# Two cross-attention and feed-forward layers, the second with position-routed tile weights

A Trainium2 kernel in Tile, and a series of changes to it. Each change is traced through the code, then its result is given.

The `step` loop runs four chunks of 512 tokens through `attention0`, `ffn0`, `attention1` and `to_slots`, each one step behind the one before, in seven steps. TensorE writes the four banks of tag `bank` and the two double-bank `sc` tiles; ScalarE and VectorE empty them into SBUF, and GpSimd does elementwise work and the indirect DMAs. In step 1 `choices` assigns each of 1,024 positions to one of eight tiles and gives it a row of a 1,920-row table, in which each block of 128 rows belongs to one tile. `to_slots` scatters tokens into `slots[e]`, and `block` loads 128 rows, multiplies them by the weights of their tile and scatters them to `out` through `pos`. The scheduler derives waits from tile accesses, but not between scatters of one group, whose dependencies `declare_no_dep` removes because "no row is written twice".

## The inputs

The reference program's inputs, by name, type and shape:

~~~text
x: float32 [2, 1024, 256]
ctx_768: float32 [2, 77, 192]
L0_xattn_w_q: float32 [256, 256]
L0_xattn_b_q: float32 [256]
L0_xattn_w_k: float32 [192, 256]
L0_xattn_b_k: float32 [256]
L0_xattn_w_v: float32 [192, 256]
L0_xattn_b_v: float32 [256]
L0_xattn_w_o: float32 [256, 256]
L0_xattn_b_o: float32 [256]
L0_ffn_router_w: float32 [8, 256]
L0_ffn_router_b: float32 [8]
L0_ffn_w1: float32 [8, 256, 1024]
L0_ffn_b1: float32 [8, 1024]
L0_ffn_w2: float32 [8, 1024, 256]
L0_ffn_b2: float32 [8, 256]
L0_ffn_gamma: float32 [256]
L0_ffn_beta: float32 [256]
L1_xattn_ln1_g: float32 [256]
L1_xattn_ln1_b: float32 [256]
L1_xattn_ln2_g: float32 [192]
L1_xattn_ln2_b: float32 [192]
L1_xattn_Wq: float32 [256, 256]
L1_xattn_bq: float32 [256]
L1_xattn_Wk: float32 [192, 256]
L1_xattn_bk: float32 [256]
L1_xattn_Wv: float32 [192, 256]
L1_xattn_bv: float32 [256]
L1_xattn_Wo: float32 [256, 256]
L1_xattn_bo: float32 [256]
L1_ffn_tile_sigs: float32 [8, 32]
L1_ffn_W: float32 [8, 256, 256]
L1_ffn_b: float32 [8, 256]
~~~

## The kernel

This version passes the check below.

~~~python
import math
from contextlib import ExitStack
import concourse.bass as bass
import concourse.tile as tile
from concourse import mybir
from concourse._compat import with_exitstack
from concourse.masks import make_identity, make_upper_triangular
F32 = mybir.dt.float32
I32 = mybir.dt.int32
AF = mybir.ActivationFunctionType
ALU = mybir.AluOpType
AX = mybir.AxisListType
PSUM = bass.MemoryType.PSUM
P = 128
B, S, D = 2, 1024, 256
L, DC = 77, 192
H, HD = 16, 16
F = 1024
NT, NP = 8, 32
NS = S // P
NB = NS + NT - 1
CH = 512
NI = CH // P
NC = B * S // CH
KC = D // P
CK = DC // 2
EPS = 1e-5
C_BQ, C_BK, C_B1, C_G1, C_BE1, C_BQ1, C_BK1, C_BV1, C_G2, C_BE2, C_MASK, C_RANK, C_STEP, C_AHEAD, C_BLOCK, C_PART, N_COL = (
    0, 2, 4, 12, 14, 16, 18, 20, 22, 24, 26, 30, 38, 46, 110, 125, 126,
)
R_BO, R_B2, R_GAMMA, R_BETA, R_BO1, R_BV, N_ROW = range(7)
@with_exitstack
def tile_blocks(ctx: ExitStack, tc: tile.TileContext, a: dict, out: bass.AP):
    nc = tc.nc
    const = ctx.enter_context(tc.tile_pool(name="const", bufs=1))
    work = ctx.enter_context(tc.tile_pool(name="work", bufs=2))
    ps1 = ctx.enter_context(tc.tile_pool(name="ps1", bufs=4, space=PSUM))
    ps2 = ctx.enter_context(tc.tile_pool(name="ps2", bufs=2, space=PSUM))
    dram = ctx.enter_context(tc.tile_pool(name="dram", bufs=1, space=bass.MemoryType.DRAM))
    slots = [dram.tile([NB * P, 2 * D], F32, name=f"slots_{e}") for e in range(B)]
    def bank(name):
        return ps1.tile([P, 512], F32, tag="bank", name=name)
    def load(name, shape, src, eng=nc.sync, tag=None, bufs=None):
        if tag is None:
            t = const.tile(shape, F32, tag=name, name=name)
        else:
            t = work.tile(shape, F32, tag=tag, name=name, bufs=bufs)
        eng.dma_start(t, src)
        return t
    def rows_of(w):
        return w.rearrange("(k p) n -> p k n", p=P)
    cx = load("cx", [L, B, DC], a["ctx"].rearrange("b l d -> l b d"))
    x_in = a["x"].rearrange("b s d -> (b s) d").rearrange("(c i p) d -> c p i d", p=P, i=NI)
    xs = [load("x_0", [P, NI, D], x_in[0], nc.scalar)]
    cols = load("cols", [P, N_COL], a["cols"])
    wk = load(
        "wk", [CK, 2, D], a["wk"].rearrange("(k p) n -> p k n", p=CK), tag="blk", bufs=4
    )
    wv = load(
        "wv", [CK, 2, D], a["wv"].rearrange("(k p) n -> p k n", p=CK), tag="blk", bufs=4
    )
    rows = load("rows", [P, N_ROW, D], a["rows"].partition_broadcast(P), nc.gpsimd)
    wq = load("wq", [P, KC, D], rows_of(a["wq"]), nc.scalar)
    wo = load("wo", [P, KC, D], rows_of(a["wo"]))
    xs.append(load("x_1", [P, NI, D], x_in[1]))
    w1 = load("w1", [P, KC, F], rows_of(a["w1"][0]))
    w2 = load("w2", [P, F // P, D], rows_of(a["w2"][0]))
    xs += [load(f"x_{c}", [P, NI, D], x_in[c]) for c in range(2, NC)]
    wk1 = load(
        "wk1", [CK, 2, D], a["wk1"].rearrange("(k p) n -> p k n", p=CK), tag="both", bufs=5
    )
    wv1 = load(
        "wv1", [CK, 2, D], a["wv1"].rearrange("(k p) n -> p k n", p=CK), tag="both", bufs=5
    )
    wqT = load("wqT", [P, KC, D], rows_of(a["wqT"]), tag="both", bufs=5)
    wo1 = load("wo1", [P, KC, D], rows_of(a["wo1"]), tag="both", bufs=5)
    sigT = load("sigT", [NP, NT], a["sigT"])
    peT = load("peT", [NP, S], a["peT"], tag="xn", bufs=3)
    def col(i, p=P):
        return cols[:p, i : i + 1]
    ident = const.tile([P, P], F32, tag="ident", name="ident")
    make_identity(nc, ident)
    mhalf = const.tile([P, NI], F32, tag="mhalf", name="mhalf")
    nc.gpsimd.memset(mhalf, -0.5)
    ones = const.tile([P, P], F32, tag="ones", name="ones")
    nc.gpsimd.memset(ones, 1.0)
    below = const.tile([P, P], F32, tag="below", name="below")
    make_upper_triangular(nc, below, val=1.0, diag=False)
    groups = {}
    def scatter(to, index, rows_in, group, last):
        i = nc.gpsimd.indirect_dma_start(
            out=to, out_offset=bass.IndirectOffsetOnAxis(ap=index, axis=0),
            in_=rows_in, in_offset=None, bounds_check=last, oob_is_err=False,
        )
        for other in groups.setdefault(group, []):
            tc.declare_no_dep(i.ins, other, reason="no row is written twice")
        groups[group].append(i.ins)
    def normed(x, n, d, name, p=P, twice=False, out=None):
        st = work.tile([P, NI, nc.vector.BN_STATS_DIM], F32, tag="st", name=f"st_{name}")
        mv = work.tile([P, NI, nc.vector.BN_AGGR_DIM], F32, tag="mv", name=f"mv_{name}")
        rs = work.tile([P, NI], F32, tag="rs", name=f"rs_{name}")
        for i in range(n):
            nc.vector.bn_stats(st[:p, i, :], x[:p, i, :])
            nc.vector.bn_aggr(mv[:p, i, :], st[:p, i, :])
        nc.vector.tensor_scalar(
            rs[:p, :n], mv[:p, :n, 1],
            1.0 + EPS if twice else 1.0, EPS * EPS if twice else EPS, ALU.mult, ALU.add,
        )
        nc.gpsimd.tensor_tensor(rs[:p, :n], rs[:p, :n], mhalf[:p, :n], ALU.pow)
        y = None
        if out is None:
            y = work.tile([P, NI, D], F32, tag="xn", name=f"n_{name}", bufs=3)
            out = [y[:p, i, :d] for i in range(n)]
        for i in range(n):
            nc.vector.tensor_scalar(
                out[i], x[:p, i, :], mv[:p, i, 0:1], rs[:p, i : i + 1],
                ALU.subtract, ALU.mult,
            )
        return y
    def transposed(x, name):
        y = work.tile([P, KC, CH], F32, tag="xT", name=f"xT_{name}")
        for k in range(KC):
            ps = bank(f"ps_xT_{name}_{k}")
            for i in range(NI):
                nc.tensor.transpose(
                    ps[:, i * P : (i + 1) * P], x[:, i, k * P : (k + 1) * P], ident
                )
            nc.scalar.copy(y[:, k, :], ps)
        return y
    def context_T(x, name, g=None, b=None):
        y = const.tile([CK, 2, B * L], F32, tag=name, name=name)
        ps = bank(f"ps_{name}").rearrange("p (k n) -> p k n", k=2)
        for k in range(2):
            for e in range(B):
                nc.tensor.transpose(
                    ps[:CK, k, e * L : (e + 1) * L],
                    x[:L, e, k * CK : (k + 1) * CK],
                    ident[:L, :L],
                )
        for k in range(2):
            if g is None:
                nc.vector.tensor_copy(y[:, k, :], ps[:CK, k, : B * L])
            else:
                nc.vector.tensor_scalar(
                    y[:, k, :], ps[:CK, k, : B * L], col(g + k, CK), col(b + k, CK),
                    ALU.mult, ALU.add,
                )
        return y
    def projected_T(w, xT, name):
        ps = bank(f"ps_{name}").rearrange("p (g n) -> p g n", g=2)
        for g in range(KC):
            for k in range(2):
                nc.tensor.matmul(
                    ps[:, g, : B * L], w[:, k, g * P : (g + 1) * P], xT[:, k, :],
                    start=k == 0, stop=k == 1,
                )
        return ps
    cxT = context_T(cx, "cxT")
    ps = projected_T(wk, cxT, "k")
    kbd = const.tile([P, B, KC, 4, L], F32, tag="kbd", name="kbd")
    for g in range(KC):
        for h in range(4):
            nc.vector.tensor_scalar(
                kbd[:, :, g, h, :],
                ps[:, g, : B * L].rearrange("p (b l) -> p b l", b=B),
                col(C_BK + g), col(C_MASK + h), ALU.add, ALU.mult,
            )
    vz = const.tile([L, B, H // 2, 2, 2, HD], F32, tag="vz", name="vz")
    nc.gpsimd.memset(vz, 0.0)
    for e in range(B):
        ps = bank(f"ps_v_{e}")
        for k in range(2):
            nc.tensor.matmul(
                ps[:L, :D], cxT[:, k, e * L : (e + 1) * L], wv[:, k, :],
                start=k == 0, stop=k == 1,
            )
        for h in range(2):
            nc.vector.tensor_tensor(
                vz[:, e, :, h, h, :],
                ps[:L, :D].rearrange("p (m h d) -> p m h d", h=2, d=HD)[:, :, h, :],
                rows[:L, R_BV, :].rearrange("p (m h d) -> p m h d", h=2, d=HD)[:, :, h, :],
                ALU.add,
            )
    def second_context():
        n2 = normed(cx, B, DC, "cx", p=L)
        x2T = context_T(n2, "x2T", C_G2, C_BE2)
        kT = work.tile([P, KC, B * L], F32, tag="hT", name="kT", bufs=10)
        vT = work.tile([P, KC, B * L], F32, tag="hT", name="vT", bufs=10)
        for y, w, bias in ((kT, wk1, C_BK1), (vT, wv1, C_BV1)):
            ps = projected_T(w, x2T, f"c{bias}")
            for g in range(KC):
                nc.vector.tensor_scalar(
                    y[:, g, :], ps[:, g, : B * L], col(bias + g), None, ALU.add
                )
        wqk = work.tile([P, KC, B * L], F32, tag="hT", name="wqk", bufs=10)
        wqkg = const.tile([P, KC, B * L], F32, tag="wqkg", name="wqkg")
        ps = bank("ps_wqk").rearrange("p (g n) -> p g n", g=2)
        for g in range(KC):
            for k in range(KC):
                nc.tensor.matmul(
                    ps[:, g, : B * L], wqT[:, k, g * P : (g + 1) * P], kT[:, k, :],
                    start=k == 0, stop=k == KC - 1,
                )
        for g in range(KC):
            nc.vector.tensor_copy(wqk[:, g, :], ps[:, g, : B * L])
            nc.vector.tensor_scalar(
                wqkg[:, g, :], ps[:, g, : B * L], col(C_G1 + g), None, ALU.mult
            )
        ps = bank("ps_row")
        for k in range(KC):
            nc.tensor.matmul(ps[:1, : B * L], col(C_BQ1 + k), kT[:, k, :], start=k == 0, stop=False)
        for k in range(KC):
            nc.tensor.matmul(
                ps[:1, : B * L], col(C_BE1 + k), wqk[:, k, :], start=False, stop=k == KC - 1
            )
        row = const.tile([1, B * L], F32, tag="row", name="row")
        nc.vector.tensor_copy(row, ps[:1, : B * L])
        vo = const.tile([L, B, D], F32, tag="vo", name="vo")
        ps = bank("ps_vo").rearrange("p (b n) -> p b n", b=B)
        for e in range(B):
            for k in range(KC):
                nc.tensor.matmul(
                    ps[:L, e, :], vT[:, k, e * L : (e + 1) * L], wo1[:, k, :],
                    start=k == 0, stop=k == KC - 1,
                )
        nc.vector.tensor_copy(vo, ps[:L])
        return wqkg, row, vo
    def choices():
        neg = const.tile([NP, NT], F32, tag="neg", name="neg")
        sign = const.tile([NP, NT], F32, tag="sign", name="sign")
        nc.vector.tensor_scalar(neg, sigT, 0.0, None, ALU.is_lt)
        nc.vector.scalar_tensor_tensor(sign, sigT, 0.0, neg, ALU.is_gt, ALU.subtract)
        ps = bank("ps_choice")[:, : NS * NT].rearrange("p (s t) -> p s t", t=NT)
        for s in range(NS):
            nc.tensor.matmul(ps[:, s, :], peT[:, s * P : (s + 1) * P], sign, start=True, stop=True)
        top = const.tile([P, NS], F32, tag="top", name="top")
        first = const.tile([P, NS], F32, tag="first", name="first")
        hit = const.tile([P, NS, NT], F32, tag="hit", name="hit")
        oh = const.tile([P, NS, NT], F32, tag="oh", name="oh")
        nc.vector.tensor_reduce(top, ps, AX.X, ALU.max)
        nc.vector.tensor_tensor(
            hit, ps, top.unsqueeze(2).to_broadcast([P, NS, NT]), ALU.is_equal
        )
        rank = cols[:, C_RANK : C_RANK + NT].unsqueeze(1).to_broadcast([P, NS, NT])
        nc.vector.tensor_tensor(hit, hit, rank, ALU.mult)
        nc.vector.tensor_reduce(first, hit, AX.X, ALU.max)
        nc.vector.tensor_tensor(
            oh, hit, first.unsqueeze(2).to_broadcast([P, NS, NT]), ALU.is_equal
        )
        tid = const.tile([P, NS], I32, tag="tid", name="tid")
        nc.vector.tensor_scalar(tid, first, -1.0, float(NT), ALU.mult, ALU.add)
        bias = const.tile([P, NS, D], F32, tag="bias", name="bias")
        for s in range(NS):
            nc.gpsimd.indirect_dma_start(
                out=bias[:, s, :], out_offset=None, in_=a["b"],
                in_offset=bass.IndirectOffsetOnAxis(ap=tid[:, s : s + 1], axis=0),
            )
        ps = bank("ps_count")[:, : 2 * NS * NT].rearrange("p (a s t) -> p a s t", a=2, t=NT)
        for i, w in enumerate((ones, below)):
            nc.tensor.matmul(
                ps[:, i].rearrange("p s t -> p (s t)"), w, oh.rearrange("p s t -> p (s t)"),
                start=True, stop=True,
            )
        ahead = cols[:, C_AHEAD : C_AHEAD + NT * NT].rearrange("p (s r) -> p s r", s=NT)
        sums = const.tile([P, NS, NT, NS], F32, tag="sums", name="sums")
        before = const.tile([P, NS, NT], F32, tag="before", name="before")
        count = const.tile([P, NT], F32, tag="count", name="count")
        nc.vector.tensor_tensor(
            sums, ps[:, 0].rearrange("p r t -> p t r").unsqueeze(1).to_broadcast([P, NS, NT, NS]),
            ahead.unsqueeze(2).to_broadcast([P, NS, NT, NS]), ALU.mult,
        )
        nc.vector.tensor_reduce(before, sums, AX.X, ALU.add)
        nc.vector.tensor_reduce(count, ps[:, 0].rearrange("p s t -> p t s"), AX.X, ALU.add)
        steps = cols[:, C_STEP : C_STEP + NS].unsqueeze(1).to_broadcast([P, NT, NS])
        full = const.tile([P, NT, NS], F32, tag="full", name="full")
        blocks = const.tile([P, NT], F32, tag="blocks", name="blocks")
        nc.vector.tensor_tensor(
            full, count.unsqueeze(2).to_broadcast([P, NT, NS]), steps, ALU.is_gt
        )
        nc.vector.tensor_reduce(blocks, full, AX.X, ALU.add)
        upto = const.tile([P, NT, NT], F32, tag="upto", name="upto")
        begin = const.tile([P, NT], F32, tag="begin", name="begin")
        nc.vector.tensor_tensor(
            upto, blocks.unsqueeze(1).to_broadcast([P, NT, NT]), ahead, ALU.mult
        )
        nc.vector.tensor_reduce(begin, upto, AX.X, ALU.add)
        end = const.tile([P, NT], F32, tag="end", name="end")
        nc.vector.tensor_tensor(end, begin, blocks, ALU.add)
        nc.vector.tensor_scalar(begin, begin, float(P), None, ALU.mult)
        at = const.tile([P, NS, NT], F32, tag="at", name="at")
        slot = const.tile([P, NS], F32, tag="slot", name="slot")
        to = const.tile([P, NS], I32, tag="to", name="to")
        nc.vector.tensor_tensor(at, ps[:, 1], before, ALU.add)
        nc.vector.tensor_tensor(
            at, at, begin.unsqueeze(1).to_broadcast([P, NS, NT]), ALU.add
        )
        nc.vector.tensor_tensor(at, at, oh, ALU.mult)
        nc.vector.tensor_reduce(slot, at, AX.X, ALU.add)
        nc.vector.tensor_copy(to, slot)
        ids = const.tile([P, NS], I32, tag="ids", name="ids")
        nc.gpsimd.iota(ids, pattern=[[P, NS]], base=0, channel_multiplier=1)
        zero = work.tile([P, 2 * D], F32, tag="blk", name="zero", bufs=4)
        nc.gpsimd.memset(zero, 0.0)
        for e in range(B):
            nc.sync.dma_start(
                slots[e].rearrange("(j p) d -> p j d", p=P),
                zero.unsqueeze(1).to_broadcast([P, NB, 2 * D]),
            )
        fill = const.tile([P, NB], I32, tag="fill", name="fill")
        nc.gpsimd.memset(fill, B * S * 4)
        pos_d = dram.tile([NB * P, 1], I32, name="pos_d")
        nc.sync.dma_start(pos_d.rearrange("(p j) one -> p (j one)", j=NB), fill)
        for s in range(NS):
            scatter(pos_d, to[:, s : s + 1], ids[:, s : s + 1], "pos", NB * P - 1)
        pos = const.tile([P, B, NB], I32, tag="pos", name="pos")
        with nc.allow_non_contiguous_dma(reason="one position each"):
            nc.sync.dma_start(pos[:, 0, :], pos_d.rearrange("(j p) one -> p (j one)", p=P))
        for e in range(1, B):
            nc.vector.tensor_scalar(pos[:, e, :], pos[:, 0, :], float(e * S), None, ALU.add)
        past = const.tile([P, NB, NT], F32, tag="past", name="past")
        which = const.tile([P, NB], F32, tag="which", name="which")
        row = const.tile([P, NB], I32, tag="row_w", name="row_w")
        nc.vector.tensor_tensor(
            past, cols[:, C_BLOCK : C_BLOCK + NB].unsqueeze(2).to_broadcast([P, NB, NT]),
            end.unsqueeze(1).to_broadcast([P, NB, NT]), ALU.is_ge,
        )
        nc.vector.tensor_reduce(which, past, AX.X, ALU.add)
        nc.vector.tensor_scalar(which, which, float(NT - 1), float(P), ALU.min, ALU.mult)
        nc.vector.tensor_scalar(row, which, col(C_PART), None, ALU.add)
        wb = const.tile([P, NB, KC * D], F32, tag="wb", name="wb")
        for j in range(NB):
            nc.gpsimd.indirect_dma_start(
                out=wb[:, j, :], out_offset=None, in_=a["wrow"],
                in_offset=bass.IndirectOffsetOnAxis(ap=row[:, j : j + 1], axis=0),
            )
        return to, pos, bias, wb
    def with_row(y, x, r, op=ALU.add):
        nc.gpsimd.tensor_tensor(y, x, rows[:, r, :].unsqueeze(1).to_broadcast([P, NI, D]), op)
    def attention0(c, x):
        e = c * CH // S
        xT = transposed(normed(x, NI, D, f"a{c}"), f"a{c}")
        with_row(x, x, R_BO)
        qT = work.tile([P, KC, CH], F32, tag="qT", name=f"qT_{c}")
        for g in range(KC):
            ps = bank(f"ps_q_{c}_{g}")
            for k in range(KC):
                nc.tensor.matmul(
                    ps, wq[:, k, g * P : (g + 1) * P], xT[:, k, :],
                    start=k == 0, stop=k == KC - 1,
                )
            nc.scalar.activation(qT[:, g, :], ps, AF.Identity, bias=col(C_BQ + g))
        for i in range(NI):
            tok = slice(i * P, (i + 1) * P)
            pTs = []
            for g in range(KC):
                n = f"{c}_{i}_{g}"
                pT = work.tile([L, H // 2, P], F32, tag="pT", name=f"pT_{n}", bufs=3)
                pTs.append(pT)
                sc = ps2.tile([P, 2, 512], F32, tag="sc", name=f"sc_{n}")
                for j in range(2):
                    half = slice(j * 64, j * 64 + 64)
                    nc.tensor.matmul(
                        sc[:, j, : 4 * L],
                        qT[half, g, tok],
                        kbd[half, e, g].rearrange("p h l -> p (h l)"),
                        start=True, stop=True,
                    )
                scv = sc[:, :, : 4 * L].rearrange("p j (h l) -> p j h l", l=L)
                mx = work.tile([P, 2, 4], F32, tag="mx", name=f"mx_{n}")
                nc.vector.tensor_reduce(mx, scv, AX.X, ALU.max)
                pr = work.tile([P, 2, 4, L], F32, tag="pr", name=f"pr_{n}", bufs=3)
                nc.vector.tensor_tensor(
                    pr, scv, mx.unsqueeze(3).to_broadcast([P, 2, 4, L]), ALU.subtract
                )
                nc.scalar.activation(pr, pr, AF.Exp, scale=1.0 / math.sqrt(HD))
                sm = work.tile([P, 2, 4], F32, tag="sm", name=f"sm_{n}")
                nc.vector.tensor_reduce(sm, pr, AX.X, ALU.add)
                nc.vector.reciprocal(sm, sm)
                nc.gpsimd.tensor_tensor(
                    pr, pr, sm.unsqueeze(3).to_broadcast([P, 2, 4, L]), ALU.mult
                )
                for j in range(2):
                    ps = bank(f"ps_pT_{n}_{j}")
                    for h in range(4):
                        nc.tensor.transpose(ps[:L, h * P : (h + 1) * P], pr[:, j, h, :], ident)
                    nc.scalar.copy(
                        pT[:, j * 4 : j * 4 + 4, :], ps[:L].rearrange("p (h t) -> p h t", h=4)
                    )
            ps = bank(f"ps_o_{c}_{i}")
            for g in range(KC):
                for m in range(4):
                    for h in range(2):
                        nc.tensor.matmul(
                            ps[32 * m : 32 * m + 32, g * P : (g + 1) * P],
                            vz[:, e, g * 4 + m, h].rearrange("p a d -> p (a d)"),
                            pTs[g][:, m * 2 + h, :],
                            start=h == 0, stop=h == 1,
                        )
            oT = work.tile([P, KC, P], F32, tag="oT", name=f"oT_{c}_{i}")
            nc.scalar.copy(oT, ps[:, : KC * P].rearrange("p (g t) -> p g t", g=KC))
            ps = bank(f"ps_y_{c}_{i}")
            for g in range(KC):
                nc.tensor.matmul(
                    ps[:, :D], oT[:, g, :], wo[:, g, :], start=g == 0, stop=g == KC - 1
                )
            nc.vector.tensor_tensor(x[:, i, :], ps[:, :D], x[:, i, :], ALU.add)
    def ffn0(c, x):
        t = normed(x, NI, D, f"f{c}")
        tT = transposed(t, f"f{c}")
        tb = work.tile([P, NI, D], F32, tag="tb", name=f"tb_{c}", bufs=1)
        with_row(tb, t, R_B2)
        with_row(x, x, R_BETA)
        hT = []
        for f in range(F // P):
            ps = bank(f"ps_h_{c}_{f}")
            for k in range(KC):
                nc.tensor.matmul(
                    ps, w1[:, k, f * P : (f + 1) * P], tT[:, k, :],
                    start=k == 0, stop=k == KC - 1,
                )
            hT.append(work.tile([P, CH], F32, tag="hT", name=f"hT_{c}_{f}", bufs=10))
            nc.scalar.activation(hT[f], ps, AF.Relu, bias=col(C_B1 + f))
        for i in range(NI):
            ps = bank(f"ps_eo_{c}_{i}")
            for f in range(F // P):
                nc.tensor.matmul(
                    ps[:, :D], hT[f][:, i * P : (i + 1) * P], w2[:, f, :],
                    start=f == 0, stop=f == F // P - 1,
                )
            nc.vector.tensor_tensor(tb[:, i, :], ps[:, :D], tb[:, i, :], ALU.add)
        z = normed(tb, NI, D, f"g{c}")
        with_row(z, z, R_GAMMA, ALU.mult)
        nc.gpsimd.tensor_tensor(x, x, z, ALU.add)
    def attention1(c, x, wqkg, row, vo):
        e = c * CH // S
        keys = slice(e * L, (e + 1) * L)
        xT = transposed(normed(x, NI, D, f"b{c}", twice=True), f"b{c}")
        with_row(x, x, R_BO1)
        ps = bank(f"ps_s1_{c}")
        for i in range(NI):
            to = ps[:, i * L : (i + 1) * L]
            for k in range(KC):
                nc.tensor.matmul(
                    to, xT[:, k, i * P : (i + 1) * P], wqkg[:, k, keys], start=k == 0, stop=False
                )
            nc.tensor.matmul(to, ones[:1, :], row[:, keys], start=False, stop=True)
        scv = ps[:, : NI * L].rearrange("p (i l) -> p i l", l=L)
        mx = work.tile([P, NI], F32, tag="mx1", name=f"mx1_{c}")
        nc.vector.tensor_reduce(mx, scv, AX.X, ALU.max)
        pr = work.tile([P, NI, L], F32, tag="pr1", name=f"pr1_{c}")
        nc.vector.tensor_tensor(pr, scv, mx.unsqueeze(2).to_broadcast([P, NI, L]), ALU.subtract)
        nc.scalar.activation(pr, pr, AF.Exp, scale=1.0 / math.sqrt(D))
        sm = work.tile([P, NI], F32, tag="sm1", name=f"sm1_{c}")
        nc.vector.tensor_reduce(sm, pr, AX.X, ALU.add)
        nc.vector.reciprocal(sm, sm)
        ps = bank(f"ps_pT1_{c}")
        for i in range(NI):
            nc.tensor.transpose(ps[:L, i * P : (i + 1) * P], pr[:, i, :], ident)
        pT = work.tile([L, CH], F32, tag="pT1", name=f"pT1_{c}")
        nc.scalar.copy(pT, ps[:L])
        for i in range(NI):
            ps = bank(f"ps_y1_{c}_{i}")
            nc.tensor.matmul(
                ps[:, :D], pT[:, i * P : (i + 1) * P], vo[:, e, :], start=True, stop=True
            )
            nc.vector.scalar_tensor_tensor(
                x[:, i, :], ps[:, :D], sm[:, i : i + 1], x[:, i, :], ALU.mult, ALU.add
            )
    def to_slots(c, x, to, bias):
        e, s0 = divmod(c * NI, NS)
        both = [
            work.tile([P, 2, D], F32, tag="both", name=f"both_{c}_{i}", bufs=5) for i in range(NI)
        ]
        normed(x, NI, D, f"h{c}", out=[y[:, 0, :] for y in both])
        for i, y in enumerate(both):
            nc.gpsimd.tensor_tensor(y[:, 1, :], x[:, i, :], bias[:, s0 + i, :], ALU.add)
            scatter(
                slots[e], to[:, s0 + i : s0 + i + 1], y.rearrange("p a d -> p (a d)"),
                f"slots{e}", NB * P - 1,
            )
    def block(e, j, pos, wb):
        n = f"{e}_{j}"
        y = work.tile([P, 2, D], F32, tag="blk", name=f"blk_{n}", bufs=4)
        nc.sync.dma_start(y.rearrange("p a d -> p (a d)"), slots[e][j * P : (j + 1) * P, :])
        ps = bank(f"ps_yT_{n}")
        for k in range(KC):
            nc.tensor.transpose(ps[:, k * P : (k + 1) * P], y[:, 0, k * P : (k + 1) * P], ident)
        yT = work.tile([P, KC * P], F32, tag="yT", name=f"yT_{n}")
        nc.scalar.copy(yT, ps[:, : KC * P])
        ps = bank(f"ps_t_{n}")
        for k in range(KC):
            nc.tensor.matmul(
                ps[:, :D], yT[:, k * P : (k + 1) * P], wb[:, j, k * D : (k + 1) * D],
                start=k == 0, stop=k == KC - 1,
            )
        r = work.tile([P, D], F32, tag="res", name=f"res_{n}", bufs=3)
        nc.vector.tensor_tensor(r, ps[:, :D], y[:, 1, :], ALU.add)
        scatter(out, pos[:, e, j : j + 1], r, "out", B * S - 1)
    second = chosen = None
    ready = []
    for step in range(NC + 3):
        a0, f0, a1, f1 = (c if 0 <= (c := step - n) < NC else None for n in range(4))
        if a0 is not None:
            attention0(a0, xs[a0])
        if f0 is not None:
            ffn0(f0, xs[f0])
        if step == 1:
            second = second_context()
            chosen = choices()
        if a1 is not None:
            attention1(a1, xs[a1], *second)
        if f1 is not None:
            to, pos, bias, wb = chosen
            to_slots(f1, xs[f1], to, bias)
            if (f1 + 1) * NI % NS == 0:
                ready += [(f1 * NI // NS, j) for j in range(NB)]
            now = len(ready) if step == NC + 2 else 8
            for e, j in ready[:now]:
                block(e, j, pos, wb)
            del ready[:now]
def _positions():
    import numpy as np
    pos = np.arange(S, dtype=np.float32)[:, None]
    div = np.exp(np.arange(0, NP, 2, dtype=np.float32) * np.float32(-math.log(10000.0) / NP))
    ang = (pos * div).astype(np.float32)
    pe = np.zeros((S, NP), np.float32)
    pe[:, 0::2] = np.sin(ang)
    pe[:, 1::2] = np.cos(ang)
    mask = (np.arange(P)[:, None] % 64 // HD == np.arange(4)).astype(np.float32)
    t = np.arange(NT)
    same = np.concatenate(
        [NT - t, P * np.arange(NS), (t[None, :] < t[:, None]).reshape(-1), np.arange(NB)]
    ).astype(np.float32)
    part = np.arange(P, dtype=np.float32)[:, None]
    return np.ascontiguousarray(pe.T), np.concatenate([mask, np.tile(same, (P, 1)), part], axis=1)
def _layout(i):
    import numpy as np
    def per_partition(v, p=P):
        v = np.asarray(v).reshape(-1, p).T
        return np.pad(v, ((0, P - p), (0, 0)))
    peT, shapes = _positions()
    cols = np.concatenate(
        [per_partition(i[n]) for n in ("L0_xattn_b_q", "L0_xattn_b_k")]
        + [per_partition(np.asarray(i["L0_ffn_b1"])[0])]
        + [
            per_partition(i["L1_xattn_" + n])
            for n in ("ln1_g", "ln1_b", "bq", "bk", "bv")
        ]
        + [per_partition(i["L1_xattn_" + n], CK) for n in ("ln2_g", "ln2_b")]
        + [shapes],
        axis=1,
    )
    rows = np.stack(
        [
            np.asarray(i["L0_xattn_b_o"]),
            np.asarray(i["L0_ffn_b2"])[0],
            np.asarray(i["L0_ffn_gamma"]),
            np.asarray(i["L0_ffn_beta"]),
            np.asarray(i["L1_xattn_bo"]),
            np.asarray(i["L0_xattn_b_v"]),
        ]
    )
    return {
        "x": i["x"],
        "ctx": i["ctx_768"],
        "cols": cols,
        "rows": rows,
        "wq": i["L0_xattn_w_q"],
        "wk": i["L0_xattn_w_k"],
        "wv": i["L0_xattn_w_v"],
        "wo": i["L0_xattn_w_o"],
        "w1": i["L0_ffn_w1"],
        "w2": i["L0_ffn_w2"],
        "wqT": np.asarray(i["L1_xattn_Wq"]).T,
        "wk1": i["L1_xattn_Wk"],
        "wv1": i["L1_xattn_Wv"],
        "wo1": i["L1_xattn_Wo"],
        "sigT": np.asarray(i["L1_ffn_tile_sigs"]).T,
        "wrow": np.asarray(i["L1_ffn_W"])
        .transpose(0, 2, 1)
        .reshape(NT, KC, P, D)
        .transpose(0, 2, 1, 3)
        .reshape(NT * P, KC * D),
        "b": i["L1_ffn_b"],
        "peT": peT,
    }
def kernel(**inputs):
    import numpy as np
    import concourse.bacc as bacc
    from concourse.bass_utils import run_bass_kernel_spmd
    nc = bacc.Bacc("TRN2", target_bir_lowering=False, num_devices=1)
    arrays, args = {}, {}
    for name, v in _layout(inputs).items():
        v = np.ascontiguousarray(v)
        arrays[f"in_{name}"] = v
        args[name] = nc.dram_tensor(
            f"in_{name}", v.shape, mybir.dt.from_np(v.dtype), kind="ExternalInput"
        ).ap()
    out = nc.dram_tensor("out_0", (B * S, D), F32, kind="ExternalOutput").ap()
    with tile.TileContext(nc) as tc:
        tile_blocks(tc, args, out)
    r = run_bass_kernel_spmd(nc, [arrays], core_ids=[0])
    return r.results[0]["out_0"].reshape(B, S, D)
~~~

## The check

Each version is built for the chip and then run in the instruction-level simulator with its race detector on. The run must end, and the outputs must be finite and agree with the reference within bounds. A version can fail by a data race (a PSUM bank conflict among them), a semaphore race, a deadlock, NaN or inf, wrong values, a read of memory that it has not written, or a refusal by the build. The simulator fills memory that was never written with NaN and refuses most reads of bytes that still belong to an earlier tile. Tile gives a tile its slot at its first write; tiles of one tag take their slots in the order in which the code first writes them, while other ready work may be reordered; a deadlock over slots is found when the kernel is built.

## Change 1, to the kernel above

~~~diff
--- before.py
+++ after.py
@@ -25,7 +25,7 @@
 KC = D // P
 CK = DC // 2
 EPS = 1e-5
-C_BQ, C_BK, C_B1, C_G1, C_BE1, C_BQ1, C_BK1, C_BV1, C_G2, C_BE2, C_MASK, C_RANK, C_STEP, C_AHEAD, C_BLOCK, C_PART, N_COL = (
+C_BQ, C_BK, C_B1, C_G1, C_BE1, C_BQ1, C_BK1, C_BV1, C_G2, C_BE2, C_MASK, C_RANK, C_STEP, C_UPTO, C_BLOCK, C_PART, N_COL = (
     0, 2, 4, 12, 14, 16, 18, 20, 22, 24, 26, 30, 38, 46, 110, 125, 126,
 )
 R_BO, R_B2, R_GAMMA, R_BETA, R_BO1, R_BV, N_ROW = range(7)
@@ -192,7 +192,7 @@
                 nc.vector.tensor_scalar(
                     y[:, g, :], ps[:, g, : B * L], col(bias + g), None, ALU.add
                 )
-        wqk = work.tile([P, KC, B * L], F32, tag="hT", name="wqk", bufs=10)
+        wqk = const.tile([P, KC, B * L], F32, tag="wqk", name="wqk")
         wqkg = const.tile([P, KC, B * L], F32, tag="wqkg", name="wqkg")
         ps = bank("ps_wqk").rearrange("p (g n) -> p g n", g=2)
         for g in range(KC):
@@ -255,44 +255,36 @@
                 out=bias[:, s, :], out_offset=None, in_=a["b"],
                 in_offset=bass.IndirectOffsetOnAxis(ap=tid[:, s : s + 1], axis=0),
             )
-        ps = bank("ps_count")[:, : 2 * NS * NT].rearrange("p (a s t) -> p a s t", a=2, t=NT)
-        for i, w in enumerate((ones, below)):
-            nc.tensor.matmul(
-                ps[:, i].rearrange("p s t -> p (s t)"), w, oh.rearrange("p s t -> p (s t)"),
-                start=True, stop=True,
-            )
-        ahead = cols[:, C_AHEAD : C_AHEAD + NT * NT].rearrange("p (s r) -> p s r", s=NT)
-        sums = const.tile([P, NS, NT, NS], F32, tag="sums", name="sums")
-        before = const.tile([P, NS, NT], F32, tag="before", name="before")
-        count = const.tile([P, NT], F32, tag="count", name="count")
-        nc.vector.tensor_tensor(
-            sums, ps[:, 0].rearrange("p r t -> p t r").unsqueeze(1).to_broadcast([P, NS, NT, NS]),
-            ahead.unsqueeze(2).to_broadcast([P, NS, NT, NS]), ALU.mult,
-        )
-        nc.vector.tensor_reduce(before, sums, AX.X, ALU.add)
-        nc.vector.tensor_reduce(count, ps[:, 0].rearrange("p s t -> p t s"), AX.X, ALU.add)
+        ps = bank("ps_before")[:, : (NS + 1) * NT].rearrange("p (s t) -> p s t", t=NT)
+        for s in range(NS):
+            for r in range(s + 1):
+                nc.tensor.matmul(
+                    ps[:, s, :], ones if r < s else below, oh[:, r, :], start=r == 0, stop=r == s
+                )
+        for r in range(NS):
+            nc.tensor.matmul(ps[:, NS, :], ones, oh[:, r, :], start=r == 0, stop=r == NS - 1)
         steps = cols[:, C_STEP : C_STEP + NS].unsqueeze(1).to_broadcast([P, NT, NS])
         full = const.tile([P, NT, NS], F32, tag="full", name="full")
         blocks = const.tile([P, NT], F32, tag="blocks", name="blocks")
         nc.vector.tensor_tensor(
-            full, count.unsqueeze(2).to_broadcast([P, NT, NS]), steps, ALU.is_gt
+            full, ps[:, NS, :].unsqueeze(2).to_broadcast([P, NT, NS]), steps, ALU.is_gt
         )
         nc.vector.tensor_reduce(blocks, full, AX.X, ALU.add)
         upto = const.tile([P, NT, NT], F32, tag="upto", name="upto")
+        end = const.tile([P, NT], F32, tag="end", name="end")
+        nc.vector.tensor_tensor(
+            upto, blocks.unsqueeze(1).to_broadcast([P, NT, NT]),
+            cols[:, C_UPTO : C_UPTO + NT * NT].rearrange("p (t u) -> p t u", t=NT), ALU.mult,
+        )
+        nc.vector.tensor_reduce(end, upto, AX.X, ALU.add)
         begin = const.tile([P, NT], F32, tag="begin", name="begin")
-        nc.vector.tensor_tensor(
-            upto, blocks.unsqueeze(1).to_broadcast([P, NT, NT]), ahead, ALU.mult
-        )
-        nc.vector.tensor_reduce(begin, upto, AX.X, ALU.add)
-        end = const.tile([P, NT], F32, tag="end", name="end")
-        nc.vector.tensor_tensor(end, begin, blocks, ALU.add)
+        nc.vector.tensor_tensor(begin, end, blocks, ALU.subtract)
         nc.vector.tensor_scalar(begin, begin, float(P), None, ALU.mult)
         at = const.tile([P, NS, NT], F32, tag="at", name="at")
         slot = const.tile([P, NS], F32, tag="slot", name="slot")
         to = const.tile([P, NS], I32, tag="to", name="to")
-        nc.vector.tensor_tensor(at, ps[:, 1], before, ALU.add)
         nc.vector.tensor_tensor(
-            at, at, begin.unsqueeze(1).to_broadcast([P, NS, NT]), ALU.add
+            at, ps[:, :NS, :], begin.unsqueeze(1).to_broadcast([P, NS, NT]), ALU.add
         )
         nc.vector.tensor_tensor(at, at, oh, ALU.mult)
         nc.vector.tensor_reduce(slot, at, AX.X, ALU.add)
@@ -529,7 +521,7 @@
     mask = (np.arange(P)[:, None] % 64 // HD == np.arange(4)).astype(np.float32)
     t = np.arange(NT)
     same = np.concatenate(
-        [NT - t, P * np.arange(NS), (t[None, :] < t[:, None]).reshape(-1), np.arange(NB)]
+        [NT - t, P * np.arange(NS), (t[None, :] <= t[:, None]).reshape(-1), np.arange(NB)]
     ).astype(np.float32)
     part = np.arange(P, dtype=np.float32)[:, None]
     return np.ascontiguousarray(pe.T), np.concatenate([mask, np.tile(same, (P, 1)), part], axis=1)
~~~

The change builds per-tile prefix counts and totals by accumulating `ones` and `below` matmuls in `ps_before`, derives `end` from an inclusive `C_UPTO` table with `begin` by subtraction, and moves `wqk` to `const`. Two things are to be checked: whether each accumulation group in the bank of `ps_before` keeps its sums when later groups start, and whether `begin`, `end` and `slot` equal their former values.

The tile `ps_before` uses 72 fp32 columns, 288 B of one 2 KiB bank. Group `s` adds `s + 1` matmuls into columns 8s to 8s + 7, and the group at index `NS` adds eight: nine groups, 44 matmuls. Each opens with `start=r == 0` and ends before the next opens. The scheduler orders accesses to one bank, and TensorE completes matmuls in program order. By the Trainium skill's page "PSUM — Partial Sum Buffer", a starting matmul clears the bank's written bits but not its data. A finished group never accumulates again, so its sums stand.

Entry `ps[:, s, :]` is the total of chunks r < s through `ones` plus the earlier tokens of chunk s through the strict `below`, which is the former `ps[:, 1]` plus `before`. Index `NS` holds the former `count`. The inclusive table makes `end` the blocks of tiles u <= t; subtracting `blocks` leaves those of u < t, the former `begin`. All values are integers up to 1,920, exact in fp32, so `slot` is unchanged. In `const`, `wqk` takes 1,248 B where `sums`, `before` and `count` gave up 2,336 B, so the pools still fit.

Verdict: it passes the check.

Result: the version passed the check.

## Change 2, to the kernel above

~~~diff
--- before.py
+++ after.py
@@ -184,8 +184,8 @@
     def second_context():
         n2 = normed(cx, B, DC, "cx", p=L)
         x2T = context_T(n2, "x2T", C_G2, C_BE2)
-        kT = work.tile([P, KC, B * L], F32, tag="hT", name="kT", bufs=10)
-        vT = work.tile([P, KC, B * L], F32, tag="hT", name="vT", bufs=10)
+        kT = const.tile([P, KC, B * L], F32, tag="kT", name="kT")
+        vT = const.tile([P, KC, B * L], F32, tag="vT", name="vT")
         for y, w, bias in ((kT, wk1, C_BK1), (vT, wv1, C_BV1)):
             ps = projected_T(w, x2T, f"c{bias}")
             for g in range(KC):
~~~

The change moves `kT` and `vT` from the ten-buffer `hT` tag of `work` to tags of their own in `const`. Two things are to be checked: whether all tiles of `const` and `work` together still fit in a partition of SBUF, and whether the remaining tiles of tag `hT`, `wqk` and those of `ffn0`, still obtain and release their slots in an order without a cycle.

Each of `kT` and `vT` is `KC * B * L` = 308 fp32, 1,232 B, padded to 1,248 B of a partition. Before the change the `const` tiles sum to 105,792 B, with `wb` at 30,720, `xs` at 16,384, `w1` and `w2` at 16,384 and `bias` at 8,192; the two new tags raise this to 108,288 B. The pool `work` sums to 105,696 B. Its `hT` tag gives nothing back: `ffn0` still asks for `[P, CH]` tiles of 2,048 B with `bufs=10`, so it stays at 20,480 B.

The Trainium skill's page "SBUF — State Buffer" leaves 224 − 16 = 208 KiB, or 212,992 B, of a partition. After `const` at most 104,704 B remain, which is at least 992 B short of what `work` needs.

The slots of `hT` hold no cycle: `wqk` is the ninth tile after `hT_0_0` to `hT_0_7`, and every later tile waits only for readers that stand earlier in the code. The pool `work` still cannot be placed, so the build stops.

Verdict: the build refuses it.

Result: the version was refused by the build.

~~~text
ValueError: Not enough space for pool "work" with 103.21875 kb per partition, max_allocated=0 in MemoryType.SB. There was 102.09375 kb per partition left
  Pool allocated at kernel.py:36
  line 601, in kernel: tile_blocks(tc, args, out)
~~~

## Change 3, to the kernel above

~~~diff
--- before.py
+++ after.py
@@ -493,7 +493,7 @@
                 ps[:, :D], yT[:, k * P : (k + 1) * P], wb[:, j, k * D : (k + 1) * D],
                 start=k == 0, stop=k == KC - 1,
             )
-        r = work.tile([P, D], F32, tag="res", name=f"res_{n}", bufs=3)
+        r = work.tile([P, D], F32, tag="res", name=f"res_{n}", bufs=4)
         nc.vector.tensor_tensor(r, ps[:, :D], y[:, 1, :], ALU.add)
         scatter(out, pos[:, e, j : j + 1], r, "out", B * S - 1)
     second = chosen = None
@@ -529,7 +529,7 @@
     mask = (np.arange(P)[:, None] % 64 // HD == np.arange(4)).astype(np.float32)
     t = np.arange(NT)
     same = np.concatenate(
-        [NT - t, P * np.arange(NS), (t[None, :] < t[:, None]).reshape(-1), np.arange(NB)]
+        [NT - t, P * np.arange(NS), (t[None, :] <= t[:, None]).reshape(-1), np.arange(NB)]
     ).astype(np.float32)
     part = np.arange(P, dtype=np.float32)[:, None]
     return np.ascontiguousarray(pe.T), np.concatenate([mask, np.tile(same, (P, 1)), part], axis=1)
~~~

The change gives the `res` tag in `block` four buffers instead of three and makes the comparison table built in `_positions` inclusive. Two things are to be checked: whether the fourth `res` buffer fits in SBUF beside the other tiles, and whether `before`, `begin` and `end`, computed in `choices` through `ahead`, still give each token its own slot in the right tile's blocks.

A `res` buffer is 256 fp32, 1,024 B. The `const` tiles take 105,792 B and `work` with the fourth buffer 106,720 B; the sum of 212,512 B lies within the about 212,800 B (208 KiB) of a partition.

In `choices`, `ahead` is now 1 for r <= s, so `before` of chunk s counts that chunk's own tokens. With n0 and n1 tokens of one tile in chunks 0 and 1, those of chunk 0 get offsets n0 to 2·n0 − 1 and those of chunk 1 get n0 + n1 to n0 + 2·n1 − 1. Both chunks hold 128 tokens, so a tile that gains takes from one that shrinks. A tile with 0 < n1 < n0 repeats rows: 20 and 16 tokens give 20–39 and 36–51.

The scatters `scatter(pos_d, to[:, s : s + 1]` for s = 0 and s = 1 then write a common row, and `declare_no_dep` has removed the wait between them, which is a data race. `begin` also moves past its tile's own blocks, which can make rows of two tiles coincide and gives blocks the weights of other tiles, but the scatters to `pos_d` for s = 0 and s = 1 already race.

Verdict: it fails with a data race.

Result: the version failed with a data race.

~~~text
RaceCondition: Single-core race (core 0)
WRITE(pos_d_1103) without proper synchronization with prior op WRITE(pos_d_1103) that updates DMASW1_49 to 32, but this WRITE only waited on DMASW1_49 >= 16. Both are SDMA packets (numbered per (queue, engine) ring, over the whole run, in the order their producers registered them): prior is packet #9 on SWDGE queue 0 (qPoolDynamic) engine 2; current is packet #10 on SWDGE queue 0 (qPoolDynamic) engine 0: different SDMA engines of one queue, and nothing but a waited semaphore orders packets across engines. Remedy: wait the earlier DMA's semaphore before issuing the later one, or keep every pack [cut]
[cut]
~~~

## Change 4, on top of change 1

~~~diff
--- before.py
+++ after.py
@@ -192,7 +192,7 @@
                 nc.vector.tensor_scalar(
                     y[:, g, :], ps[:, g, : B * L], col(bias + g), None, ALU.add
                 )
-        wqk = const.tile([P, KC, B * L], F32, tag="wqk", name="wqk")
+        wqk = work.tile([P, KC, B * L], F32, tag="hT", name="wqk", bufs=10)
         wqkg = const.tile([P, KC, B * L], F32, tag="wqkg", name="wqkg")
         ps = bank("ps_wqk").rearrange("p (g n) -> p g n", g=2)
         for g in range(KC):
~~~

The change moves `wqk` from a tag of its own in `const` to the ten-buffer `hT` tag of `work`. Two things are to be checked: whether `wqk`, `kT`, `vT` and the `hT` tiles of `ffn0` can each obtain a slot without a cycle of waits, and whether `wqk` keeps its slot until the last `ps_row` matmul has read it.

The tiles of tag `hT` are first written in the order `hT_0_0` to `hT_0_7`, `kT`, `vT`, `wqk`, then `hT_1_0` onward. The first ten fill the ten slots, so `wqk`, the eleventh, waits for the release of one of the eight tiles of `ffn0(0)`. `hT_0_0` is last read by the first matmul into `ps_eo_0_3`, which needs only `hT`, `w2` and a bank that stands before `ps_wqk` in the order of tag `bank`. Nothing there depends on `wqk`. The tiles of `ffn0(1)` need slots whose readers, down to `ps_row` and `ps_vo`, also stand before them in the code. Every wait points backward, so no cycle closes.

`wqk` holds 1,232 B in a slot of 2,048 B. VectorE writes it with two `tensor_copy` instructions; the two `ps_row` matmuls with `col(C_BE1 + k)` read it. The release of a tile depends on all its accessors, so the later `hT` tile that takes this slot waits for the second of these matmuls. The data stays whole until then.

Verdict: it passes the check.

Result: the version passed the check.

## Change 5, on top of change 4

~~~diff
--- before.py
+++ after.py
@@ -291,13 +291,6 @@
         nc.vector.tensor_copy(to, slot)
         ids = const.tile([P, NS], I32, tag="ids", name="ids")
         nc.gpsimd.iota(ids, pattern=[[P, NS]], base=0, channel_multiplier=1)
-        zero = work.tile([P, 2 * D], F32, tag="blk", name="zero", bufs=4)
-        nc.gpsimd.memset(zero, 0.0)
-        for e in range(B):
-            nc.sync.dma_start(
-                slots[e].rearrange("(j p) d -> p j d", p=P),
-                zero.unsqueeze(1).to_broadcast([P, NB, 2 * D]),
-            )
         fill = const.tile([P, NB], I32, tag="fill", name="fill")
         nc.gpsimd.memset(fill, B * S * 4)
         pos_d = dram.tile([NB * P, 1], I32, name="pos_d")
~~~

The change removes the `zero` tile and the two DMAs that filled every row of `slots` with zeros before the scatters. Two things are to be checked: whether every row of `slots` that `block` loads has been written by then, and whether the remaining tiles of tag `blk` obtain their four slots in an order without a cycle.

Each `slots[e]` has `NB * P` = 1,920 rows. With the two fill DMAs gone, the only writers are the scatters in `to_slots`: two chunks of four scatters with 128 rows each, 1,024 rows. The other 896 rows are never written. They are the ends of the last blocks of tiles whose count is no multiple of 128, and the blocks past the last `end`.

`block` loads `slots[e][j * P : (j + 1) * P, :]` whole for every j from 0 to 14. The loads for e = 0 start in step 4, once `to_slots` has handled chunk 1, and those that cover unwritten rows read the NaN fill of `slots[0]`. The `pos` entries of such rows, 8,192 and up, lie past the bound of 2,047 and would keep them out of `out`, but the load comes first.

In tag `blk` the order is `wk`, `wv`, then the 30 `blk` tiles. Each waits only for earlier readers, such as the add into `r`, so four slots suffice. The NaN rows decide the outcome.

Verdict: it produces NaN or inf.

Result: the version produced NaN or inf.

~~~text
NonfiniteError: slots_0_69 has 22528 nan elements, 34.375%
~~~

## Change 6, on top of change 4

~~~diff
--- before.py
+++ after.py
@@ -485,7 +485,7 @@
                 ps[:, :D], yT[:, k * P : (k + 1) * P], wb[:, j, k * D : (k + 1) * D],
                 start=k == 0, stop=k == KC - 1,
             )
-        r = work.tile([P, D], F32, tag="res", name=f"res_{n}", bufs=3)
+        r = work.tile([P, D], F32, tag="res", name=f"res_{n}", bufs=4)
         nc.vector.tensor_tensor(r, ps[:, :D], y[:, 1, :], ALU.add)
         scatter(out, pos[:, e, j : j + 1], r, "out", B * S - 1)
     second = chosen = None
~~~

The change gives the `res` tag in `block` four buffers instead of three. Two things are to be checked: whether the tiles of `const` and `work` with the additional buffer still fit in a partition of SBUF, and whether each `res` buffer is reused only after the scatter to `out` that reads it has completed.

In the version it starts from, the `const` tiles sum to 103,456 B of a partition, since `sums`, `before` and `count` are gone and `wqk` lies in `work`. The pool `work` sums to 105,696 B with three `res` buffers of 256 fp32. The fourth adds 1,024 B, which makes 106,720 B. Together the pools take 210,176 B, below the about 212,800 B (208 KiB) that a partition offers.

VectorE writes `r` with `nc.vector.tensor_tensor(r, ps[:, :D], y[:, 1, :], ALU.add)`, and `scatter(out, ...)` reads it through an indirect DMA. There are 30 blocks for four buffers, so from the fifth on a write needs a released slot. The release depends on every accessor of the tile, the DMA included, and a DMA counts as done only at its full 16 increments. `declare_no_dep` names only pairs of scatters, `i.ins` and `other`, so the edge from a scatter to the next VectorE write of its buffer remains. The scatters may overlap each other, because each token's position occurs once and padding rows lie past `B * S - 1`.

Verdict: it passes the check.

Result: the version passed the check.

## Change 7, on top of change 4

~~~diff
--- before.py
+++ after.py
@@ -184,8 +184,8 @@
     def second_context():
         n2 = normed(cx, B, DC, "cx", p=L)
         x2T = context_T(n2, "x2T", C_G2, C_BE2)
-        kT = work.tile([P, KC, B * L], F32, tag="hT", name="kT", bufs=10)
-        vT = work.tile([P, KC, B * L], F32, tag="hT", name="vT", bufs=10)
+        kT = const.tile([P, KC, B * L], F32, tag="kT", name="kT")
+        vT = const.tile([P, KC, B * L], F32, tag="vT", name="vT")
         for y, w, bias in ((kT, wk1, C_BK1), (vT, wv1, C_BV1)):
             ps = projected_T(w, x2T, f"c{bias}")
             for g in range(KC):
~~~

The change moves `kT` and `vT` from the ten-buffer `hT` tag of `work` to tags of their own in `const`. Two things are to be checked: whether `wqk` and the `hT` tiles of `ffn0` still take and release their slots without a cycle, and whether the two new `const` tiles fit in SBUF beside the tiles that `choices` now allocates.

With `kT` and `vT` gone from tag `hT`, its tiles are first written in the order `hT_0_0` to `hT_0_7`, `wqk`, `hT_1_0`, `hT_1_1` and so on. `wqk` takes the ninth slot and `hT_1_0` the tenth, both without a wait. `hT_1_1`, the eleventh, needs a release from `ffn0(0)`, whose tiles are last read by the matmuls into `ps_eo_0_3`. `wqk` is last read by the second loop into `ps_row`. All these readers stand before `ffn0(1)` in the code, and at most eight tiles of one `ffn0` are live together, so each wait points backward and no cycle closes.

Each new `const` tile is 308 fp32, 1,232 B, padded to 1,248 B. The `const` tiles of the version it starts from sum to 103,456 B, without `sums`, `before` and `count`; two more make 105,952 B. The pool `work` stays at 105,696 B, because `[P, CH]` tiles keep the ten `hT` slots at 2,048 B. The sum of 211,648 B lies below the about 212,800 B (208 KiB) of a partition.

Verdict: it passes the check.

Result: the version passed the check.
